# A change to a kernel

A Trainium2 kernel in raw Bass. Each change is traced through the code before it is run; then its result is given, and at the end why.

## The inputs

From the reference program:

~~~python
kernel_name = 'mk_vit_tower_d1_tok_img768_r4_b7b4ca'
~~~

The reference program's inputs, by name, type and shape:

~~~text
x: float32 [16, 3, 96, 96]
L0_tok_W: float32 [192, 768]
L0_tok_b: float32 [192]
L0_attn_w_in: float32 [192, 768]
L0_attn_b_in: float32 [768]
L0_attn_w_filt: float32 [64, 192]
L0_attn_b_filt: float32 [192]
L0_attn_w_short: float32 [192, 1, 3]
L0_attn_b_short: float32 [192]
L0_attn_w_out: float32 [192, 192]
L0_attn_b_out: float32 [192]
L0_ffn_router_w: float32 [192, 8]
L0_ffn_router_b: float32 [8]
L0_ffn_w1: float32 [8, 192, 288]
L0_ffn_b1: float32 [8, 288]
L0_ffn_w2: float32 [8, 288, 192]
L0_ffn_b2: float32 [8, 192]
~~~

## The kernel

This version passes the check below. Parts that the changes do not touch are left out, as marked.

~~~python
import math
import concourse.bass as bass
from concourse import mybir
from contextlib import ExitStack
D = 192
DA, DB = 128, 64
IMAGES, SEQ = 16, 36
TOK = IMAGES * SEQ
TT = [(s, min(128, TOK - s)) for s in range(0, TOK, 128)]
NT = len(TT)
PIX = 768
KP = PIX // 128
PAIRS = IMAGES // 2
PTOK = 2 * SEQ
POINTS = 54
PF = 2 * POINTS
HALF = TOK // 2
HIM = IMAGES // 2
TAPS = 64
E = 8
HID = 288
HC = E * HID // 128
GATE_COL = [(192, 128), (320, 128), (448, 128), (576, 128), (704, 64)]
P_BZA, P_BZB, P_BV1A, P_BV2A, P_BV2B, P_WSA, P_WSB, P_BSA, P_BSB, P_B1 = 0, 1, 2, 3, 4, 5, 8, 11, 12, 13
NPAR = P_B1 + HC
CHUNKS = [(0, 1), (2, 3, 4)]
EPS = 1e-5
LN2_STEPS = {0: 2, 1: 3, 3: 4}
ROUTE_STEP = 9
PIECES = 6
W1P = HC * 128 // PIECES
W2P = HC // PIECES
WARM = 11
RING = 5
TR2_BANK = (4, 2, 4, 5, 4)
G_LAG, DOWN_LAG = 1, 4
# ... lines 37 to 40 left out
def columns(pack):
    at, found = 0, {}
    for name, width in pack.items():
        found[name] = slice(at, at + width)
        at += width
    return found
def build(nc, xt, tokw, win, binx, rows128, rows65, rows108, late128, b2, w1, w2, c_sel, out):
    f32, f32r, u32 = mybir.dt.float32, mybir.dt.float32r, mybir.dt.uint32
    ALU, ACT, AX = mybir.AluOpType, mybir.ActivationFunctionType, mybir.AxisListType
    ctx = ExitStack()
    with ctx:
        def sb(name, shape, dt=f32):
            return ctx.enter_context(nc.sbuf_tensor(name, shape, dt))
        def sem(name):
            return ctx.enter_context(nc.semaphore(name))
# ... lines 56 to 72 left out
        inv_s = pk108[:, at["inv"]].rearrange("p (a t) -> p a t", a=2)
# ... lines 74 to 91 left out
        h_s = sb("h_s", [128, NT, D])
        hb_s = sb("hb_s", [128, NT, D])
        h2_s = sb("h2_s", [128, NT, D])
        o_s = h_s
        st = [sb(f"st{n}", [128, NT, 6]) for n in range(2)]
        mv = [sb(f"mv{n}", [128, NT, 2]) for n in range(2)]
        sd = [sb(f"sd{n}", [128, NT]) for n in range(2)]
        rs = [sb(f"rs{n}", [128, NT]) for n in range(2)]
        xn = sb("xn", [128, NT, 2 * DA])
        xt32 = sb("xt32", [128, 2, TOK])
        xth = sb("xth", [128, 2, TOK], f32r)
        xtl = sb("xtl", [128, TOK], f32r)
        spec_s = sb("spec_s", [PF, 2, D])
        xp_s = win_s[:PTOK + 1, :, :].rearrange("p a n -> p (a n)").rearrange("p (g d) -> p g d", d=D)
        p_s = [x_s[:PF, n * PAIRS * D:(n + 1) * PAIRS * D].rearrange("p (g d) -> p g d", d=D) for n in range(2)]
        zs_a = sb("zs_a", [DA, 2, HALF])
        zs_b = sb("zs_b", [128, 2, HALF])
        u_a = g_a = zs_a
        u_b = sb("u_b", [DB, 2, HALF])
        g_b = u_b
        xs_a = sb("xs_a", [DA, TOK])
        xs_b = sb("xs_b", [DB, TOK])
        yt_a = y_a = sb("y_a", [DA, TOK])
        yt_b = y_b = sb("y_b", [DB, TOK])
        lg = sb("lg", [128, NT, E])
        mx = sb("mx", [128, NT, E])
        ix = sb("ix", [128, NT, E], u32)
        ixf = sb("ixf", [128, NT, 2])
        dl = sb("dl", [128, NT, E])
        ex = sb("ex", [128, NT, E])
        m1 = sb("m1", [128, NT, E])
        m2 = sb("m2", [128, NT, E])
        mk = sb("mk", [128, NT, E])
        em = sb("em", [128, NT, E])
        se = sb("se", [128, NT])
        re = sb("re", [128, NT])
        gt = sb("gt", [128, NT, E])
        ghl = sb("ghl", [128, NT, 2 * E])
        gT = sb("gT", [2 * E, TOK], f32r)
        CW = max(sum(TT[t][1] for t in ts) for ts in CHUNKS)
        ge, gm = (x_s[:, n * RING * CW:(n + 1) * RING * CW].rearrange("p (r c) -> p r c", c=CW) for n in range(2))
        gmh = sb("gmh", [128, RING, CW], f32r)
        gml = sb("gml", [128, RING, CW], f32r)
        bank = [ctx.enter_context(nc.psum_tensor(f"bank{i}", [128, 512], f32)) for i in range(8)]
        ld_tokw, ld_win, ld_128, ld_65, ld_108, ld_late, ld_b2, ld_binx, ld_sel, stored = map(
            sem, ["ld_tokw", "ld_win", "ld_128", "ld_65", "ld_108", "ld_late", "ld_b2", "ld_binx", "ld_sel", "stored"])
        ld_w1, ld_w2 = ([sem(f"ld_{n}_{q}") for q in range(PIECES)] for n in ("w1", "w2"))
        ld_x = [sem(f"ld_x{t}") for t in range(NT)]
        tok_done, spec_mm, tr_done, px_done, fwd_done, gate_mm, inv_done, wo_done = map(
            sem, ["tok_done", "spec_mm", "tr_done", "px_done", "fwd_done", "gate_mm", "inv_done", "wo_done"])
        tr2_done, rt_done, gtr_done, up_done, gb_done, down_done, acc_done = map(
            sem, ["tr2_done", "rt_done", "gtr_done", "up_done", "gb_done", "down_done", "acc_done"])
        win_hi, w1_hi, w2_hi, sm_hi, win_lo, w1_lo, w2_lo, sm_lo = map(
            sem, ["win_hi", "w1_hi", "w2_hi", "sm_hi", "win_lo", "w1_lo", "w2_lo", "sm_lo"])
        idle_set, powers_set = sem("idle_set"), sem("powers_set")
        eps_set, lg_set, spec_ev, h_ready, hb_ready, h2_ready = map(
            sem, ["eps_set", "lg_set", "spec_ev", "h_ready", "hb_ready", "h2_ready"])
        xt_ready = sem("xt_ready")
        eps_added = [sem(f"eps_added{k}") for k in (1, 2)]
        stat, var_ready, sd_ready, rs_ready, xn_ready, hi_ready, split = (
            [sem(f"{n}{k}") for k in (1, 2)] for n in
            ("stat", "var_ready", "sd_ready", "rs_ready", "xn_ready", "hi_ready", "split"))
        px_ev, spec_mul, silu_done, gate_done, xs_mid, xs_step, y_done, yt_done = map(
            sem, ["px_ev", "spec_mul", "silu_done", "gate_done", "xs_mid", "xs_step", "y_done", "yt_done"])
        lg_ev, mx_ready, dl_ready, ix_ready, best, exp_done, sum_ready, ghl_ready, gT_ready = map(
            sem, ["lg_ev", "mx_ready", "dl_ready", "ix_ready", "best", "exp_done", "sum_ready", "ghl_ready", "gT_ready"])
        gelu_done, gm_done, gmh_done, gml_done, fin_done = map(
            sem, ["gelu_done", "gm_done", "gmh_done", "gml_done", "fin_done"])
        steps = [(c, j) for c in range(len(CHUNKS)) for j in range(HC)]
        NS = len(steps)
        def chunk_cols(c):
            s = TT[CHUNKS[c][0]][0]
            return s, sum(TT[t][1] for t in CHUNKS[c])
        def piece1(q):
            return stage[:, q, :].rearrange("p (a n) -> p a n", a=2)
        def piece2(q):
            return stage[:, q, :W2P * D].rearrange("p (j d) -> p j d", d=D)
        def transposed(b, rows):
            return bank[b][:, :256].rearrange("p (a c) -> p a c", a=2)[:, :, :rows]
        def tile_of(token):
            return token // 128
        block = ctx.enter_context(nc.Block())
        @block.sync
        def _(sp):
            def load_x(t):
                s, n = TT[t]
                sp.dma_start(x_s[:, KP * s:KP * (s + n)], xt[:, KP * s:KP * (s + n)]).then_inc(ld_x[t], 16)
            load_x(0)
            load_x(1)
            load_x(2)
            sp.dma_start(win_s[:, :, :], win).then_inc(ld_win, 16)
            load_x(3)
            load_x(4)
            for q in range(PIECES):
                sp.dma_start(stage[:, q, :], w1[:, q, :]).then_inc(ld_w1[q], 16)
            sp.wait_ge(win_lo, 2)
            sp.dma_start(xp_s[PTOK:PTOK + 1, :, :], binx.partition_broadcast(PAIRS).rearrange("(o g) d -> o g d", o=1)).then_inc(ld_binx, 16)
            for q in range(PIECES):
                sp.wait_ge(w1_lo, q + 1)
                sp.dma_start(stage[:, q, :W2P * D], w2[:, q, :]).then_inc(ld_w2[q], 16)
            for t, (s, n) in enumerate(TT):
                sp.wait_ge(fin_done, t + 1)
                sp.dma_start(out[s:s + n, :], o_s[:n, t, :]).then_inc(stored, 16)
            sp.wait_ge(stored, 16 * NT)
        @block.gpsimd
        def _(pool):
# ... lines 198 to 203 left out
            def low_w1(q):
                pool.wait_ge(w1_hi, q + 1)
                c = slice(q * W1P, (q + 1) * W1P)
                g.tensor_tensor(w1_l[:, :, c], piece1(q), w1_h[:, :, c].bitcast(f32), ALU.subtract).then_inc(w1_lo, 1)
            def low_w2(q):
                pool.wait_ge(w2_hi, q + 1)
                c = slice(q * W2P, (q + 1) * W2P)
                g.tensor_tensor(w2_l[:, c, :], piece2(q), w2_h[:, c, :].bitcast(f32), ALU.subtract).then_inc(w2_lo, 1)
            def with_bias(t):
                rows = TT[t][1]
                pool.wait_ge(h_ready, t + 1)
                g.tensor_tensor(hb_s[:rows, t, :], h_s[:rows, t, :], bout_s[:rows, :], ALU.add).then_inc(hb_ready, 1)
            for k in range(2):
                pool.wait_ge(win_hi, k + 1)
# ... lines 218 to 222 left out
            def inverse_deviation(n, t):
                rows = TT[t][1]
                pool.wait_ge(var_ready[n], t + 1)
                g.tensor_scalar(mv[n][:rows, t, 1:2], mv[n][:rows, t, 1:2], EPS, None, ALU.add).then_inc(eps_added[n], 1)
                pool.wait_ge(eps_added[n], 1 if n == 0 else t + 1)
                g.tensor_tensor(rs[n][:rows, t:t + 1], mv[n][:rows, t, 1:2], minus_half[:rows, :], ALU.pow).then_inc(rs_ready[n], 1)
            def exponentials(c):
                ts = CHUNKS[c]
                w = slice(ts[0], ts[-1] + 1)
                pool.wait_ge(dl_ready, c + 1)
                g.tensor_tensor(ex[:, w, :], euler[:, :len(ts) * E].rearrange("p (t e) -> p t e", e=E), dl[:, w, :], ALU.pow).then_inc(exp_done, 1)
# ... lines 234 to 259 left out
        def _(act):
# ... lines 261 to 265 left out
            act.dma_start(pkl[:, :], late128).then_inc(ld_late, 16)
            def cut_high(dst, src, done):
                nc.scalar.activation(dst, src, ACT.Copy).then_inc(done, 1)
            def deviation(t):
                rows = TT[t][1]
                act.wait_ge(var_ready[0], t + 1)
                nc.scalar.activation(sd[0][:rows, t:t + 1], mv[0][:rows, t, 1:2], ACT.Sqrt,
                                     bias=eps_s[:rows, :]).then_inc(sd_ready[0], 1)
            def high_w1(q):
                act.wait_ge(ld_w1[q], 16)
                cut_high(w1_h[:, :, q * W1P:(q + 1) * W1P], piece1(q), w1_hi)
            def high_w2(q):
                act.wait_ge(ld_w2[q], 16)
                cut_high(w2_h[:, q * W2P:(q + 1) * W2P, :], piece2(q), w2_hi)
            def cut_tile(n, t, done, b):
                s, rows = TT[t]
                act.wait_ge(done, t + 1)
                nc.scalar.activation(xth[:, :, s:s + rows], transposed(b, rows), ACT.Copy).then_inc(hi_ready[n], 1)
            def keep(t, b):
                s, rows = TT[t]
                nc.scalar.activation(xt32[:, :, s:s + rows], transposed(b, rows), ACT.Copy).then_inc(xt_ready, 1)
            tables = [ACT.Sqrt, ACT.Silu, ACT.Exp, ACT.Gelu]
            def load_table(function):
                nc.scalar.activation(scrap[:, tables.index(function)][:, None], eps_s[:, :], function)
            def filter_spectrum():
                act.wait_ge(spec_mm, 1)
                nc.scalar.activation(spec_s[:, :, :], bank[5][:PF, :2 * D].rearrange("p (a d) -> p a d", a=2),
                                     ACT.Copy).then_inc(spec_ev, 1)
            def exponentials(c):
                ts = CHUNKS[c]
                w = slice(ts[0], ts[-1] + 1)
                act.wait_ge(dl_ready, c + 1)
                nc.scalar.activation(ex[:, w, :], dl[:, w, :], ACT.Exp).then_inc(exp_done, 1)
# ... lines 299 to 321 left out
            def short_mid(h):
                act.wait_ge(xt_ready, (3, NT)[h])
                c = slice(h * HALF, (h + 1) * HALF)
                nc.scalar.activation(xs_a[:, c], xt32[:, 0, c], ACT.Identity, bias=par_s[:, P_BSA:P_BSA + 1],
                                     scale=par_s[:, P_WSA + 1:P_WSA + 2]).then_inc(xs_mid, 1)
                nc.scalar.activation(xs_b[:, c], xt32[0:DB, 1, c], ACT.Identity, bias=par_s[0:DB, P_BSB:P_BSB + 1],
                                     scale=par_s[0:DB, P_WSB + 1:P_WSB + 2]).then_inc(xs_mid, 1)
            def project(p):
                act.wait_ge(px_done, p + 1)
                nc.scalar.activation(xp_s[:PTOK, 2 * p:2 * p + 2, :], bank[4][:PTOK, :2 * D].rearrange("p (a d) -> p a d", a=2),
                                     ACT.Copy).then_inc(px_ev, 1)
            def silu_a(h):
                act.wait_ge(gate_mm, 5 * h + 1)
                nc.scalar.activation(zs_a[:, h, :], bank[6 + (5 * h) % 2][:, :HALF], ACT.Silu,
                                     bias=par_s[:, P_BZA:P_BZA + 1]).then_inc(silu_done, 1)
            def silu_b(h):
                act.wait_ge(gate_mm, 5 * h + 2)
                nc.scalar.activation(zs_b[64:128, h, :], bank[6 + (5 * h + 1) % 2][0:64, :HALF], ACT.Silu,
                                     bias=par_s[0:64, P_BZB:P_BZB + 1]).then_inc(silu_done, 1)
            project(0)
            cut_tile(0, 3, tr_done, 3)
# ... lines 343 to 369 left out
            def gelu(i):
                c, j = steps[i]
                w = chunk_cols(c)[1]
                act.wait_ge(up_done, i + 1)
                if i >= RING:
                    act.wait_ge(gm_done, i - RING + 1)
                nc.scalar.activation(ge[:, i % RING, :w], bank[6 + i % 2][:, :w], ACT.Gelu,
                                     bias=par_s[:, P_B1 + j:P_B1 + j + 1]).then_inc(gelu_done, 1)
            def high(i):
                w = chunk_cols(steps[i][0])[1]
                act.wait_ge(gm_done, i + 1)
                if i >= RING:
                    act.wait_ge(down_done, i - RING + 1)
                nc.scalar.activation(gmh[:, i % RING, :w], gm[:, i % RING, :w], ACT.Copy).then_inc(gmh_done, 1)
            for i in range(NS + 1):
                if i < NS:
                    gelu(i)
                if i >= 1:
                    high(i - 1)
                if i - 5 in LN2_STEPS:
                    t = LN2_STEPS[i - 5]
                    cut_tile(1, t, tr2_done, TR2_BANK[t])
        @block.vector
        def _(dve):
            v = nc.vector
            v.memset(idle[:, :], 0.0).then_inc(idle_set, 1)
            def stats(n, t, src):
                rows = TT[t][1]
                dve.wait_ge((h_ready, h2_ready)[n], t + 1)
                v.bn_stats(st[n][:rows, t, :], src[:rows, t, :]).then_inc(stat[n], 1)
                dve.wait_ge(stat[n], t + 1)
                v.bn_aggr(mv[n][:rows, t, :], st[n][:rows, t, :]).then_inc(var_ready[n], 1)
            def embed(t):
                rows = TT[t][1]
                dve.wait_ge(tok_done, t + 1)
                v.tensor_tensor(h_s[:rows, t, :], bank[t % 2][:rows, :D], tokb_s[:rows, :], ALU.add).then_inc(h_ready, 1)
                stats(0, t, h_s)
            def normalise(n, t, src):
                rows = TT[t][1]
                if n == 0 and t < NT - 1:
                    dve.wait_ge(sd_ready[0], t + 1)
                    v.reciprocal(rs[n][:rows, t:t + 1], sd[n][:rows, t:t + 1]).then_inc(rs_ready[n], 1)
                dve.wait_ge(rs_ready[n], t + 1)
                v.tensor_scalar(xn[:rows, t, :DA], src[:rows, t, :DA], mv[n][:rows, t, 0:1], rs[n][:rows, t:t + 1],
                                ALU.subtract, ALU.mult).then_inc(xn_ready[n], 1)
                v.tensor_scalar(xn[:rows, t, DA:].rearrange("p (a d) -> p a d", a=2),
                                src[:rows, t:t + 1, DA:].broadcast_to([rows, 2, DB]), mv[n][:rows, t, 0:1],
                                rs[n][:rows, t:t + 1], ALU.subtract, ALU.mult).then_inc(xn_ready[n], 1)
            def cut(n, t):
                s, rows = TT[t]
                c = slice(s, s + rows)
                dve.wait_ge(hi_ready[n], t + 1)
                if n == 0:
                    dve.wait_ge(xt_ready, t + 1)
                    src = xt32[:, :, c]
                else:
                    src = transposed(TR2_BANK[t], rows)
                v.tensor_tensor(xtl[:, c], src[:, 0], xth[:, 0, c].bitcast(f32), ALU.subtract).then_inc(split[n], 1)
                v.tensor_tensor(xth[64:128, 1, c], src[64:128, 1], xth[64:128, 1, c].bitcast(f32),
                                ALU.subtract).then_inc(split[n], 1)
            def spectrum(p):
                dve.wait_ge(fwd_done, p + 1)
                dve.wait_ge(spec_ev, 1)
                for k in range(2):
                    v.tensor_tensor(p_s[k][:, 2 * p:2 * p + 2, :], bank[5][:PF, :2 * D].rearrange("p (a d) -> p a d", a=2),
                                    spec_s[:, k:k + 1, :].broadcast_to([PF, 2, D]), ALU.mult).then_inc(spec_mul, 1)
            def short(h):
                im = slice(h * HIM, (h + 1) * HIM)
                for k, (xs, x, w) in enumerate(((xs_a, xt32[:, 0, :], P_WSA), (xs_b, xt32[0:DB, 1, :], P_WSB))):
                    rows = (DA, DB)[k]
                    xv = x.rearrange("p (b l) -> p b l", l=SEQ)[:, im, :]
                    sv = xs[:, :].rearrange("p (b l) -> p b l", l=SEQ)[:, im, :]
                    dve.wait_ge(xs_mid, 2 * h + k + 1)
                    v.scalar_tensor_tensor(sv[:, :, 1:], xv[:, :, :-1], par_s[0:rows, w:w + 1], sv[:, :, 1:],
                                           ALU.mult, ALU.add).then_inc(xs_step, 1)
                for k, (xs, x, w) in enumerate(((xs_a, xt32[:, 0, :], P_WSA), (xs_b, xt32[0:DB, 1, :], P_WSB))):
                    rows = (DA, DB)[k]
                    xv = x.rearrange("p (b l) -> p b l", l=SEQ)[:, im, :]
                    sv = xs[:, :].rearrange("p (b l) -> p b l", l=SEQ)[:, im, :]
                    dve.wait_ge(xs_step, 4 * h + k + 1)
                    v.scalar_tensor_tensor(sv[:, :, :-1], xv[:, :, 1:], par_s[0:rows, w + 2:w + 3], sv[:, :, :-1],
                                           ALU.mult, ALU.add).then_inc(xs_step, 1)
            def gate_bank(h, m):
                return bank[6 + (5 * h + m) % 2]
            def first_gate_b(h):
                dve.wait_ge(silu_done, 2 * h + 2)
                v.scalar_tensor_tensor(u_b[:, h, :], gate_bank(h, 1)[64:128, :HALF], par_s[64:128, P_BZB:P_BZB + 1],
                                       zs_b[64:128, h, :], ALU.add, ALU.mult).then_inc(gate_done, 1)
            def first_gate_a(h):
                dve.wait_ge(gate_mm, 5 * h + 3)
                v.scalar_tensor_tensor(u_a[:, h, :], gate_bank(h, 2)[:, :HALF], par_s[:, P_BV1A:P_BV1A + 1],
                                       zs_a[:, h, :], ALU.add, ALU.mult).then_inc(gate_done, 1)
            def second_gate_a(h):
                dve.wait_ge(gate_mm, 5 * h + 4)
                dve.wait_ge(gate_done, 4 * h + 2)
                v.scalar_tensor_tensor(g_a[:, h, :], gate_bank(h, 3)[:, :HALF], par_s[:, P_BV2A:P_BV2A + 1],
                                       u_a[:, h, :], ALU.add, ALU.mult).then_inc(gate_done, 1)
            def second_gate_b(h):
                dve.wait_ge(gate_mm, 5 * h + 5)
                v.scalar_tensor_tensor(g_b[:, h, :], gate_bank(h, 4)[0:DB, :HALF], par_s[0:DB, P_BV2B:P_BV2B + 1],
                                       u_b[:, h, :], ALU.add, ALU.mult).then_inc(gate_done, 1)
            def mix(h):
                c = slice(h * HALF, (h + 1) * HALF)
                dve.wait_ge(gate_done, 4 * h + 4)
                dve.wait_ge(xs_step, 4 * h + 4)
                for k, (y, yt, g, xs, r) in enumerate(((y_a, yt_a, g_a, xs_a, DA), (y_b, yt_b, g_b, xs_b, DB))):
                    dve.wait_ge(inv_done, 2 * h + k + 1)
                    v.tensor_tensor(y[:, c], bank[k][:r, :HALF], g[:, h, :], ALU.mult).then_inc(y_done, 1)
                    dve.wait_ge(y_done, 2 * h + k + 1)
                    v.tensor_tensor(yt[:, c], y[:, c], xs[:, c], ALU.add).then_inc(yt_done, 1)
            def residual(t):
                rows = TT[t][1]
                dve.wait_ge(wo_done, t + 1)
                dve.wait_ge(hb_ready, t + 1)
                v.tensor_tensor(h2_s[:rows, t, :], bank[2 + t % 2][:rows, :D], hb_s[:rows, t, :], ALU.add).then_inc(h2_ready, 1)
            def logits(c):
                ts = CHUNKS[c]
                n, w = len(ts), slice(ts[0], ts[-1] + 1)
                dve.wait_ge(lg_set, 1)
                dve.wait_ge(rt_done, c + 1)
                for t in ts:
                    rows = TT[t][1]
                    v.tensor_tensor(lg[:rows, t, :], bank[5][:rows, t * E:(t + 1) * E], rb_s[:rows, :], ALU.add).then_inc(lg_ev, 1)
                for t in ts:
                    dve.wait_ge(lg_ev, t + 1)
                    v.max(mx[:, t, :], lg[:, t, :]).then_inc(mx_ready, 1)
                dve.wait_ge(mx_ready, ts[-1] + 1)
                v.tensor_tensor(dl[:, w, :], lg[:, w, :], mx[:, w, 0:1].broadcast_to([128, n, E]), ALU.subtract).then_inc(dl_ready, 1)
                for t in ts:
                    last = v.max_index(ix[:, t, :], mx[:, t, :], lg[:, t, :])
                last.then_inc(ix_ready, 1)
                dve.wait_ge(ix_ready, 2 * c + 1)
                v.tensor_copy(ixf[:, w, :], ix[:, w, 0:2]).then_inc(ix_ready, 1)
                dve.wait_ge(ix_ready, 2 * c + 2)
                iota = iota_s[:, None, :].broadcast_to([128, n, E])
                v.tensor_tensor(m1[:, w, :], iota, ixf[:, w, 0:1].broadcast_to([128, n, E]), ALU.is_equal).then_inc(best, 1)
                v.tensor_tensor(m2[:, w, :], iota, ixf[:, w, 1:2].broadcast_to([128, n, E]), ALU.is_equal).then_inc(best, 1)
                dve.wait_ge(best, 4 * c + 2)
                v.tensor_tensor(mk[:, w, :], m1[:, w, :], m2[:, w, :], ALU.add).then_inc(best, 1)
            def gate_values(c):
                ts = CHUNKS[c]
                n, w = len(ts), slice(ts[0], ts[-1] + 1)
                dve.wait_ge(exp_done, c + 1)
                v.reduce_sum(se[:, w], ex[:, w, :], axis=AX.X).then_inc(sum_ready, 1)
                dve.wait_ge(best, 4 * c + 3)
                v.tensor_tensor(em[:, w, :], ex[:, w, :], mk[:, w, :], ALU.mult).then_inc(best, 1)
                dve.wait_ge(sum_ready, 2 * c + 1)
                v.reciprocal(re[:, w], se[:, w]).then_inc(sum_ready, 1)
                dve.wait_ge(best, 4 * c + 4)
                dve.wait_ge(sum_ready, 2 * c + 2)
                v.tensor_tensor(gt[:, w, :], em[:, w, :], re[:, w, None].broadcast_to([128, n, E]), ALU.mult).then_inc(ghl_ready, 1)
                dve.wait_ge(ghl_ready, 3 * c + 1)
                v.tensor_copy(ghl[:, w, 0:E].bitcast(f32r), gt[:, w, :]).then_inc(ghl_ready, 1)
                dve.wait_ge(ghl_ready, 3 * c + 2)
                v.tensor_tensor(ghl[:, w, E:2 * E], gt[:, w, :], ghl[:, w, 0:E], ALU.subtract).then_inc(ghl_ready, 1)
            def gates_down(c):
                s, cols = chunk_cols(c)
                dve.wait_ge(gtr_done, c + 1)
                v.tensor_copy(gT[:, s:s + cols], bank[5][:2 * E, :cols]).then_inc(gT_ready, 1)
            def weigh(i):
                w = chunk_cols(steps[i][0])[1]
                dve.wait_ge(gelu_done, i + 1)
                dve.wait_ge(gb_done, i + 1)
                v.tensor_tensor(gm[:, i % RING, :w], bank[i % 2][:, :w], ge[:, i % RING, :w], ALU.mult).then_inc(gm_done, 1)
            def low(i):
                w = chunk_cols(steps[i][0])[1]
                dve.wait_ge(gmh_done, i + 1)
                v.tensor_tensor(gml[:, i % RING, :w], gm[:, i % RING, :w], gmh[:, i % RING, :w].bitcast(f32),
                                ALU.subtract).then_inc(gml_done, 1)
            def finish(c):
                for k, t in enumerate(CHUNKS[c]):
                    rows = TT[t][1]
                    if k < len(CHUNKS[c]) - 1:
                        dve.wait_ge(acc_done, t + 1 - c)
                    else:
                        dve.wait_ge(down_done, (c + 1) * HC)
                    v.tensor_tensor(o_s[:rows, t, :], bank[2 + k][:rows, :D], h2_s[:rows, t, :], ALU.add).then_inc(fin_done, 1)
            dve.wait_ge(ld_128, 16)
            embed(0)
            normalise(0, 0, h_s)
            embed(1)
            normalise(0, 1, h_s)
            embed(2)
            cut(0, 0)
            normalise(0, 2, h_s)
            cut(0, 1)
            embed(3)
            cut(0, 2)
            normalise(0, 3, h_s)
            embed(4)
            normalise(0, 4, h_s)
            cut(0, 3)
            first_gate_b(0)
            spectrum(0)
            first_gate_a(0)
            second_gate_a(0)
            cut(0, 4)
            spectrum(1)
            second_gate_b(0)
            short(0)
            mix(0)
            first_gate_b(1)
            spectrum(2)
            residual(0)
            stats(1, 0, h2_s)
            residual(1)
            stats(1, 1, h2_s)
            normalise(1, 0, h2_s)
            first_gate_a(1)
            normalise(1, 1, h2_s)
            spectrum(3)
            second_gate_a(1)
            cut(1, 0)
            cut(1, 1)
            second_gate_b(1)
            logits(0)
            short(1)
            gate_values(0)
            mix(1)
            gates_down(0)
            residual(2)
            residual(3)
            residual(4)
            for i in range(NS + 1):
                if i < NS:
                    weigh(i)
                if i >= 1:
                    low(i - 1)
                if i in LN2_STEPS:
                    stats(1, LN2_STEPS[i], h2_s)
                if i - 1 in LN2_STEPS:
                    normalise(1, LN2_STEPS[i - 1], h2_s)
                if i - 4 in LN2_STEPS:
                    cut(1, LN2_STEPS[i - 4])
                if i == ROUTE_STEP:
                    logits(1)
                if i == ROUTE_STEP + 4:
                    gate_values(1)
                if i == ROUTE_STEP + 5:
                    gates_down(1)
                if i == HC + DOWN_LAG - G_LAG - 1:
                    finish(0)
            finish(1)
        @block.tensor
        def _(pe):
            mm = nc.tensor.matmul
            def five(dst, rows, cols, n, w_h, w_l, x_side, start=True, stop=True):
                terms = ((xth[:, 0], w_h[:, 0]), (xth[:, 0], w_l[:, 0]), (xtl, w_h[:, 0]),
                         (xth[:, 1], w_h[:, 1]), (xth[:, 1], w_l[:, 1]))
                for k, (x, w) in enumerate(terms):
                    a, b = x[:, rows], w[:, cols]
                    if x_side == "moving":
                        a, b = b, a
                    last = mm(dst, a, b, start=start and k == 0, stop=stop and k == len(terms) - 1)
                return last
            pe.wait_ge(idle_set, 1)
            for _ in range(WARM):
                mm(bank[7][:, :], idle[:, :128], idle[:, :], start=True, stop=True)
            def filter_spectrum():
                pe.wait_ge(ld_65, 16)
                for k in range(2):
                    last = mm(bank[5][:PF, k * D:(k + 1) * D], basis_s[:, k, :], waug_s, start=True, stop=True)
                last.then_inc(spec_mm, 1)
            def embed(t):
                s, n = TT[t]
                pe.wait_ge(ld_x[t], 16)
                if t >= 2:
                    pe.wait_ge(h_ready, t - 1)
                for k in range(KP):
                    last = mm(bank[t % 2][:n, :D], x_s[:, KP * s + k * n:KP * s + (k + 1) * n], tokw_s[:, k, :],
                              start=k == 0, stop=k == KP - 1)
                last.then_inc(tok_done, 1)
            def transpose(n, t, b, done):
                rows = TT[t][1]
                pe.wait_ge(xn_ready[n], 2 * t + 2)
                if n == 1 and t == 3:
                    pe.wait_ge(gT_ready, 1)
                if n == 1 and t == 0:
                    pe.wait_ge(px_ev, 4)
                if n == 0 and t >= 2:
                    pe.wait_ge(xt_ready, t - 1)
                if n == 1 and t == 1:
                    pe.wait_ge(h2_ready, 2)
                if n == 1 and t >= 2:
                    pe.wait_ge(split[1], 2 * (t - 1))
                dst = transposed(b, rows)
                nc.tensor.transpose(dst[:, 0], xn[:rows, t, 0:DA], ident_s[:rows, :rows])
                nc.tensor.transpose(dst[:, 1], xn[:rows, t, DA:], ident_s[:rows, :rows]).then_inc(done, 1)
            def project(p):
                pe.wait_ge(split[0], 2 * (tile_of((2 * p + 2) * PTOK - 1) + 1))
                if p == 0:
                    pe.wait_ge(win_lo, 2)
                else:
                    pe.wait_ge(px_ev, p)
                for q in range(2):
                    g = 2 * p + q
                    last = five(bank[4][:PTOK, q * D:(q + 1) * D], slice(g * PTOK, (g + 1) * PTOK), slice(0, D), 0,
                                win_h, win_l, "stationary")
                last.then_inc(px_done, 1)
            def forward(p):
                pe.wait_ge(px_ev, p + 1)
                if p == 0:
                    pe.wait_ge(ld_binx, 16)
                    pe.wait_ge(ld_108, 16)
                    pe.wait_ge(spec_ev, 1)
                else:
                    pe.wait_ge(spec_mul, 2 * p)
                mm(bank[5][:PF, :2 * D], fwd_s, xp_s[:, 2 * p:2 * p + 2, :], start=True, stop=True).then_inc(fwd_done, 1)
            def gate(h, m):
                i = 5 * h + m
                if m == 0:
                    pe.wait_ge(split[0], 2 * (tile_of((h + 1) * HALF - 1) + 1))
                if i == 0:
                    pe.wait_ge(win_lo, 2)
                if i >= 2:
                    j = i - 2
                    if j % 5 == 0:
                        pe.wait_ge(silu_done, 2 * (j // 5) + 1)
                    else:
                        pe.wait_ge(gate_done, 4 * (j // 5) + j % 5)
                c0, w = GATE_COL[m]
                five(bank[6 + i % 2][:w, :HALF], slice(h * HALF, (h + 1) * HALF), slice(c0, c0 + w), 0,
                     win_h, win_l, "moving").then_inc(gate_mm, 1)
            def inverse(h):
                pe.wait_ge(spec_mul, 4 * (h + 1))
                if h == 0:
                    pe.wait_ge(h_ready, NT)
                else:
                    pe.wait_ge(y_done, 2)
                for k, (d0, d1) in enumerate(((0, DA), (DA, D))):
                    for g in range(PAIRS // 2):
                        for part in range(2):
                            last = mm(bank[k][:d1 - d0, g * PTOK:(g + 1) * PTOK], p_s[part][:, h * PAIRS // 2 + g, d0:d1],
                                      inv_s[:, part, :], start=part == 0, stop=part == 1)
                    last.then_inc(inv_done, 1)
            def merge(t):
                s, n = TT[t]
                pe.wait_ge(yt_done, 2 * ((s + n - 1) // HALF + 1))
                if t == 2:
                    pe.wait_ge(split[1], 4)
                if t < 2:
                    pe.wait_ge(xt_ready, NT)
                    pe.wait_ge(ld_late, 16)
                else:
                    pe.wait_ge(h2_ready, t - 1)
                b = bank[2 + t % 2][:n, :D]
                mm(b, yt_a[:, s:s + n], woa_s, start=True, stop=False)
                mm(b, yt_b[:, s:s + n], wob_s, start=False, stop=True).then_inc(wo_done, 1)
            def logits(c):
                if c == 0:
                    pe.wait_ge(sm_lo, 2)
                    pe.wait_ge(spec_mul, 8)
                pe.wait_ge(split[1], 2 * (CHUNKS[c][-1] + 1))
                for t in CHUNKS[c]:
                    s, n = TT[t]
                    last = five(bank[5][:n, t * E:(t + 1) * E], slice(s, s + n), slice(0, E), 1, rw_h, rw_l, "stationary")
                last.then_inc(rt_done, 1)
            def gates_across(c):
                pe.wait_ge(ghl_ready, 3 * c + 3)
                s0 = chunk_cols(c)[0]
                for t in CHUNKS[c]:
                    s, n = TT[t]
                    last = nc.tensor.transpose(bank[5][:2 * E, s - s0:s - s0 + n], ghl[:n, t, :], ident_s[:n, :n])
                last.then_inc(gtr_done, 1)
            def up(i):
                c, j = steps[i]
                s, w = chunk_cols(c)
                if i == 0:
                    pe.wait_ge(gate_done, 8)
                if i >= 2:
                    pe.wait_ge(gelu_done, i - 1)
                if c == 0 and j % 3 == 0:
                    pe.wait_ge(w1_lo, j // 3 + 1)
                five(bank[6 + i % 2][:, :w], slice(s, s + w), slice(j * 128, (j + 1) * 128), 1, w1_h, w1_l,
                     "moving").then_inc(up_done, 1)
            def spread(i):
                c, j = steps[i]
                s, w = chunk_cols(c)
                if i == 0:
                    pe.wait_ge(ld_sel, 16)
                    pe.wait_ge(y_done, 4)
                if j == 0:
                    pe.wait_ge(gT_ready, c + 1)
                if i >= 2:
                    pe.wait_ge(gm_done, i - 1)
                mm(bank[i % 2][:, :w], sel_r[:, j * 128:(j + 1) * 128], gT[:, s:s + w], start=True,
                   stop=True).then_inc(gb_done, 1)
            def down(i):
                c, j = steps[i]
                s0 = chunk_cols(c)[0]
                pe.wait_ge(gmh_done, i + 1)
                pe.wait_ge(gml_done, i + 1)
                if c == 0 and j % 3 == 0:
                    pe.wait_ge(w2_lo, j // 3 + 1)
                if j == 0:
                    if c == 0:
                        pe.wait_ge(h2_ready, NT)
                    else:
                        pe.wait_ge(fin_done, len(CHUNKS[0]))
                r = i % RING
                for k, t in enumerate(CHUNKS[c]):
                    s, n = TT[t]
                    acc = bank[2 + k][:n, :D]
                    rows = slice(s - s0, s - s0 + n)
                    if j == 0:
                        mm(acc, gT[:, s:s + n], b2_h[:, :], start=True, stop=False)
                        mm(acc, gT[:, s:s + n], b2_l[:, :], start=False, stop=False)
                    mm(acc, gmh[:, r, rows], w2_h[:, j, :], start=False, stop=False)
                    mm(acc, gmh[:, r, rows], w2_l[:, j, :], start=False, stop=False)
                    last = mm(acc, gml[:, r, rows], w2_h[:, j, :], start=False, stop=j == HC - 1)
                    if j == HC - 1 and k < len(CHUNKS[c]) - 1:
                        last.then_inc(acc_done, 1)
                last.then_inc(down_done, 1)
            pe.wait_ge(ld_tokw, 16)
            embed(0)
            embed(1)
            embed(2)
            pe.wait_ge(ld_128, 16)
            transpose(0, 0, 2, tr_done)
            filter_spectrum()
            transpose(0, 1, 3, tr_done)
            embed(3)
            transpose(0, 2, 2, tr_done)
            embed(4)
            project(0)
            gate(0, 0)
            transpose(0, 3, 3, tr_done)
            gate(0, 1)
            project(1)
            transpose(0, 4, 2, tr_done)
            forward(0)
            gate(0, 2)
            gate(0, 3)
            forward(1)
            gate(0, 4)
            project(2)
            gate(1, 0)
            inverse(0)
            forward(2)
            gate(1, 1)
            project(3)
            merge(0)
            merge(1)
            gate(1, 2)
            gate(1, 3)
            forward(3)
            transpose(1, 0, TR2_BANK[0], tr2_done)
            gate(1, 4)
            transpose(1, 1, TR2_BANK[1], tr2_done)
            logits(0)
            inverse(1)
            gates_across(0)
            for i in range(NS + DOWN_LAG):
                if i < NS:
                    up(i)
                if i == 1:
                    merge(2)
                    merge(3)
                    merge(4)
                if 0 <= i - G_LAG < NS:
                    spread(i - G_LAG)
                if i >= DOWN_LAG:
                    down(i - DOWN_LAG)
                if i - 4 in LN2_STEPS:
                    t = LN2_STEPS[i - 4]
                    transpose(1, t, TR2_BANK[t], tr2_done)
                if i == ROUTE_STEP:
                    logits(1)
                if i == ROUTE_STEP + 6:
                    gates_across(1)
def constants():
    import numpy as np
# ... lines 842 to 849 left out
    basis = np.concatenate([basis, basis], 1).transpose(2, 0, 1)
    fwd = np.zeros((PTOK + 1, PF))
    inv = np.zeros((PF, 2, PTOK))
    theta = turn * np.outer(f_all, k - SEQ // 2)
    weight = np.where((f_all == 0) | (f_all == POINTS // 2), 1.0, 2.0)[:, None] / POINTS
# ... lines 855 to 857 left out
    for b in range(2):
        rows, cols = slice(b * SEQ, (b + 1) * SEQ), slice(b * POINTS, (b + 1) * POINTS)
        fwd[rows, cols] = trig.T
        inv[cols, 0, rows] = first
        inv[cols, 1, rows] = second
    fwd[PTOK] = fwd.sum(0)
    expert = np.arange(HC * 128) // HID
    sel = np.tile((np.arange(E)[:, None] == expert[None, :]), (2, 1))
    made = dict(basis=basis.reshape(TAPS + 1, -1), fwd=fwd, inv=inv.reshape(PF, -1), ident=np.eye(128),
                iota=np.tile(np.arange(E), (128, 1)), sel=sel)
    return {n: np.ascontiguousarray(a, dtype=np.float32) for n, a in made.items()}
def kernel(x, L0_tok_W, L0_tok_b, L0_attn_w_in, L0_attn_b_in, L0_attn_w_filt, L0_attn_b_filt,
# ... lines 870 to 874 left out
    def split_rows(w, twice):
        return w[:DA], np.concatenate([w[DA:], w[DA:]]) if twice else w[DA:]
# ... lines 877 to 899 left out
    def pack(rows, layout, **parts):
        assert {n: p.shape[1] for n, p in parts.items()} == layout, (rows, layout)
        return np.concatenate([np.pad(p, ((0, rows - len(p)), (0, 0))) for p in parts.values()], 1)
    def all_rows(row):
        return np.tile(row, (128, 1))
# ... lines 905 to 916 left out
    args = [nc.dram_tensor(k, v.shape, mybir.dt.from_np(v.dtype), kind="ExternalInput").ap() for k, v in arrays.items()]
    out = nc.dram_tensor("out", (TOK, D), mybir.dt.float32, kind="ExternalOutput").ap()
# ... lines 919 to 922 left out
~~~

## The check

Each version is built for the chip and then run in the instruction-level simulator with its race detector on. The run must end, and the outputs must be finite and agree with the reference within bounds. A version can fail by a data race, a semaphore race, a deadlock, NaN or inf, wrong values, a read of memory that it has not written, or a refusal by the build. The simulator fills memory that was never written with NaN and refuses most reads of bytes that still belong to an earlier tile.

## Change 1, to the kernel above

~~~diff
--- before.py
+++ after.py
@@ -137,8 +137,8 @@
             sem, ["ld_tokw", "ld_win", "ld_128", "ld_65", "ld_108", "ld_late", "ld_b2", "ld_binx", "ld_sel", "stored"])
         ld_w1, ld_w2 = ([sem(f"ld_{n}_{q}") for q in range(PIECES)] for n in ("w1", "w2"))
         ld_x = [sem(f"ld_x{t}") for t in range(NT)]
-        tok_done, spec_mm, tr_done, px_done, fwd_done, gate_mm, inv_done, wo_done = map(
-            sem, ["tok_done", "spec_mm", "tr_done", "px_done", "fwd_done", "gate_mm", "inv_done", "wo_done"])
+        tok_done, spec_mm, tr_done, px_done, fwd_done, gate_mm, wo_done = map(
+            sem, ["tok_done", "spec_mm", "tr_done", "px_done", "fwd_done", "gate_mm", "wo_done"])
         tr2_done, rt_done, gtr_done, up_done, gb_done, down_done, acc_done = map(
             sem, ["tr2_done", "rt_done", "gtr_done", "up_done", "gb_done", "down_done", "acc_done"])
         win_hi, w1_hi, w2_hi, sm_hi, win_lo, w1_lo, w2_lo, sm_lo = map(
@@ -151,8 +151,9 @@
         stat, var_ready, sd_ready, rs_ready, xn_ready, hi_ready, split = (
             [sem(f"{n}{k}") for k in (1, 2)] for n in
             ("stat", "var_ready", "sd_ready", "rs_ready", "xn_ready", "hi_ready", "split"))
-        px_ev, spec_mul, silu_done, gate_done, xs_mid, xs_step, y_done, yt_done = map(
-            sem, ["px_ev", "spec_mul", "silu_done", "gate_done", "xs_mid", "xs_step", "y_done", "yt_done"])
+        px_ev, spec_mul, silu_done, gate_done, xs_mid, xs_step, yt_done = map(
+            sem, ["px_ev", "spec_mul", "silu_done", "gate_done", "xs_mid", "xs_step", "yt_done"])
+        inv_done, y_done = ([sem(f"{n}_{k}") for k in "ab"] for n in ("inv_done", "y_done"))
         lg_ev, mx_ready, dl_ready, ix_ready, best, exp_done, sum_ready, ghl_ready, gT_ready = map(
             sem, ["lg_ev", "mx_ready", "dl_ready", "ix_ready", "best", "exp_done", "sum_ready", "ghl_ready", "gT_ready"])
         gelu_done, gm_done, gmh_done, gml_done, fin_done = map(
@@ -393,17 +394,20 @@
         def _(dve):
             v = nc.vector
             v.memset(idle[:, :], 0.0).then_inc(idle_set, 1)
-            def stats(n, t, src):
-                rows = TT[t][1]
-                dve.wait_ge((h_ready, h2_ready)[n], t + 1)
-                v.bn_stats(st[n][:rows, t, :], src[:rows, t, :]).then_inc(stat[n], 1)
-                dve.wait_ge(stat[n], t + 1)
-                v.bn_aggr(mv[n][:rows, t, :], st[n][:rows, t, :]).then_inc(var_ready[n], 1)
+            def stats(n, tiles, src):
+                for t in tiles:
+                    rows = TT[t][1]
+                    dve.wait_ge((h_ready, h2_ready)[n], t + 1)
+                    v.bn_stats(st[n][:rows, t, :], src[:rows, t, :]).then_inc(stat[n], 1)
+                for t in tiles:
+                    rows = TT[t][1]
+                    dve.wait_ge(stat[n], t + 1)
+                    v.bn_aggr(mv[n][:rows, t, :], st[n][:rows, t, :]).then_inc(var_ready[n], 1)
             def embed(t):
                 rows = TT[t][1]
                 dve.wait_ge(tok_done, t + 1)
                 v.tensor_tensor(h_s[:rows, t, :], bank[t % 2][:rows, :D], tokb_s[:rows, :], ALU.add).then_inc(h_ready, 1)
-                stats(0, t, h_s)
+                stats(0, (t,), h_s)
             def normalise(n, t, src):
                 rows = TT[t][1]
                 if n == 0 and t < NT - 1:
@@ -473,9 +477,9 @@
                 dve.wait_ge(gate_done, 4 * h + 4)
                 dve.wait_ge(xs_step, 4 * h + 4)
                 for k, (y, yt, g, xs, r) in enumerate(((y_a, yt_a, g_a, xs_a, DA), (y_b, yt_b, g_b, xs_b, DB))):
-                    dve.wait_ge(inv_done, 2 * h + k + 1)
-                    v.tensor_tensor(y[:, c], bank[k][:r, :HALF], g[:, h, :], ALU.mult).then_inc(y_done, 1)
-                    dve.wait_ge(y_done, 2 * h + k + 1)
+                    dve.wait_ge(inv_done[k], h + 1)
+                    v.tensor_tensor(y[:, c], bank[k][:r, :HALF], g[:, h, :], ALU.mult).then_inc(y_done[k], 1)
+                    dve.wait_ge(y_done[k], h + 1)
                     v.tensor_tensor(yt[:, c], y[:, c], xs[:, c], ALU.add).then_inc(yt_done, 1)
             def residual(t):
                 rows = TT[t][1]
@@ -568,14 +572,13 @@
             second_gate_b(0)
             short(0)
             mix(0)
+            spectrum(2)
             first_gate_b(1)
-            spectrum(2)
             residual(0)
-            stats(1, 0, h2_s)
             residual(1)
-            stats(1, 1, h2_s)
+            stats(1, CHUNKS[0], h2_s)
+            first_gate_a(1)
             normalise(1, 0, h2_s)
-            first_gate_a(1)
             normalise(1, 1, h2_s)
             spectrum(3)
             second_gate_a(1)
@@ -583,8 +586,8 @@
             cut(1, 1)
             second_gate_b(1)
             logits(0)
+            gate_values(0)
             short(1)
-            gate_values(0)
             mix(1)
             gates_down(0)
             residual(2)
@@ -596,7 +599,7 @@
                 if i >= 1:
                     low(i - 1)
                 if i in LN2_STEPS:
-                    stats(1, LN2_STEPS[i], h2_s)
+                    stats(1, (LN2_STEPS[i],), h2_s)
                 if i - 1 in LN2_STEPS:
                     normalise(1, LN2_STEPS[i - 1], h2_s)
                 if i - 4 in LN2_STEPS:
@@ -690,18 +693,18 @@
                 c0, w = GATE_COL[m]
                 five(bank[6 + i % 2][:w, :HALF], slice(h * HALF, (h + 1) * HALF), slice(c0, c0 + w), 0,
                      win_h, win_l, "moving").then_inc(gate_mm, 1)
-            def inverse(h):
+            def inverse(h, k):
                 pe.wait_ge(spec_mul, 4 * (h + 1))
                 if h == 0:
                     pe.wait_ge(h_ready, NT)
                 else:
-                    pe.wait_ge(y_done, 2)
-                for k, (d0, d1) in enumerate(((0, DA), (DA, D))):
-                    for g in range(PAIRS // 2):
-                        for part in range(2):
-                            last = mm(bank[k][:d1 - d0, g * PTOK:(g + 1) * PTOK], p_s[part][:, h * PAIRS // 2 + g, d0:d1],
-                                      inv_s[:, part, :], start=part == 0, stop=part == 1)
-                    last.then_inc(inv_done, 1)
+                    pe.wait_ge(y_done[k], 1)
+                d0, d1 = ((0, DA), (DA, D))[k]
+                for g in range(PAIRS // 2):
+                    for part in range(2):
+                        last = mm(bank[k][:d1 - d0, g * PTOK:(g + 1) * PTOK], p_s[part][:, h * PAIRS // 2 + g, d0:d1],
+                                  inv_s[:, part, :], start=part == 0, stop=part == 1)
+                last.then_inc(inv_done[k], 1)
             def merge(t):
                 s, n = TT[t]
                 pe.wait_ge(yt_done, 2 * ((s + n - 1) // HALF + 1))
@@ -747,7 +750,8 @@
                 s, w = chunk_cols(c)
                 if i == 0:
                     pe.wait_ge(ld_sel, 16)
-                    pe.wait_ge(y_done, 4)
+                    for k in range(2):
+                        pe.wait_ge(y_done[k], 2)
                 if j == 0:
                     pe.wait_ge(gT_ready, c + 1)
                 if i >= 2:
@@ -804,20 +808,22 @@
             gate(0, 4)
             project(2)
             gate(1, 0)
-            inverse(0)
+            inverse(0, 0)
+            inverse(0, 1)
             forward(2)
             gate(1, 1)
             project(3)
             merge(0)
             merge(1)
+            forward(3)
             gate(1, 2)
             gate(1, 3)
-            forward(3)
+            gate(1, 4)
             transpose(1, 0, TR2_BANK[0], tr2_done)
-            gate(1, 4)
             transpose(1, 1, TR2_BANK[1], tr2_done)
+            inverse(1, 1)
             logits(0)
-            inverse(1)
+            inverse(1, 0)
             gates_across(0)
             for i in range(NS + DOWN_LAG):
                 if i < NS:
~~~

### Trace

1. The diff, in order.
- Semaphores: `inv_done` and `y_done` become two-element lists.
- `stats(n, tiles, src)`: all `bn_stats`, then all `bn_aggr`; touches `st`, `mv`, `stat`, `var_ready`.
- `mix`: waits and increments on `inv_done[k]`, `y_done[k]`; banks 0 and 1.
- Vector order: `spectrum(2)` ahead of `first_gate_b(1)`; both residuals before `stats(1, CHUNKS[0], h2_s)`; `first_gate_a(1)` ahead of `normalise(1, 0, h2_s)`; `gate_values(0)` ahead of `short(1)`; one-tuple for the loop `stats`.
- `inverse(h, k)` handles one bank.
- `spread(0)` waits on both `y_done[k]`.
- Tensor order: `forward(3)` ahead of `gate(1, 2)`, `gate(1, 4)` ahead of `transpose(1, 0)`, `inverse(1, 1)` before and `inverse(1, 0)` after `logits(0)`.

2. Split counters. `inverse(0, 0)` brings `inv_done[0]` to 1 and `inverse(0, 1)` brings `inv_done[1]` to 1. `mix(0)` waits `h + 1` = 1 on each. At h=1 each reaches 2, and `mix(1)` waits for 2. `y_done[k]` is 1 after `mix(0)` and 2 after `mix(1)`. Could inverse order matter, since (1,1) comes before (1,0)? With one counter it would, but `dve.wait_ge(inv_done[k], h + 1)` names the bank. The inner `dve.wait_ge(y_done[k], h + 1)` still covers the in-place read of `y` for `yt`, a same-engine read after write that the Trainium skill's Vector page says needs a semaphore. No old scalar use of either name remains in the printed code; two more semaphores make about a hundred in all, below the 256 on the core, of which some are reserved.

3. Banks 0 and 1. `inverse(1, 1)` overwrites bank 1, last read by `mix(0)` k=1; `pe.wait_ge(y_done[k], 1)` with k=1 orders that. `inverse(1, 0)` overwrites bank 0 behind `y_done[0]` 1. Then `spread(0)` writes bank 0 and `spread(1)` bank 1, both behind the two waits for 2 in `spread(0)`. Each k writes four 72-column groups, 288 columns, start and stop on the two parts of a group; no group is left open across `logits(0)`, which writes bank 5 anyway. Closed.

4. `p_s` bytes. `spectrum(2)` writes pairs 4 and 5 while `inverse(0, k)` reads pairs 0..3, disjoint. `inverse(1, k)` reads pairs 4..7 behind `spec_mul` 8. `ge` and `gm` alias `x_s`. Could `gelu(0)` overwrite pairs while `inverse(1, 0)` reads? `gelu(0)` waits `up_done` 1, and `up(0)` is issued after `inverse(1, 0)`; matmuls complete in program order per the PSUM page of the Trainium skill. `weigh(0)` follows `gelu_done` 1.

5. Bank 5. `forward(3)` moves earlier but keeps `spec_mul` 6, reached by both products of `spectrum(2)`, so the bank has been read. `fwd_done` 4 then feeds `spectrum(3)`. `logits(0)` keeps `spec_mul` 8. `gates_across(0)` overwrites the logits after `ghl_ready` 3, which follows the Vector waits on `lg_ev` 1 and 2. Ordered.

6. Gate banks for h=1. Indices are 5..9, banks 7, 6, 7, 6, 7. `gate(1, 2)` (i=7) waits `silu_done` 3, the read of bank 7. `gate(1, 3)` (i=8) waits `gate_done` 5 from `first_gate_b(1)`, the read of bank 6. `gate(1, 4)` (i=9) waits `gate_done` 6 from `first_gate_a(1)`, the read of bank 7. Vector order of the four products is still b, a, second a, second b, so the counts 5, 6, 7, 8 keep their meaning.

7. Does the new order cycle? Vector after `mix(0)`: `spectrum(2)` needs `forward(2)`, issued after the h=0 inverses. `first_gate_b(1)` needs `gate(1, 1)`, which waits `gate_done` 4, already passed. Residuals need `merge(0)`, `merge(1)`: `yt_done` 2 from `mix(0)`. Then `first_gate_a(1)` needs `gate_mm` 8, thus `forward(3)` ahead of it: `px_ev` 4 and `spec_mul` 6, both independent of anything later on Vector. `gate(1, 4)` needs `first_gate_a(1)`, which precedes the normalises. The transposes need `xn_ready[1]` 2 and 4. `second_gate_b(1)` needs `gate_mm` 10, issued before the transposes. No cycle in printed lines.

8. The ACT order in lines 343-369 is left out. Could ACT place `project(3)` after something needing `gate(1, 2)` or later? ACT's printed gate waits reach only `gate_mm` 7, and `cut_tile(1, 0)` depends on a transpose that itself waits `px_ev` 4, so it cannot precede `project(3)` in passing code. That closes without the missing lines.

9. The Pool order in lines 234-259 is partly left out. `var_ready[1]` 1 now follows `residual(1)`, which needs `hb_ready` 2. A Pool queue with `inverse_deviation(1, 0)` ahead of `with_bias(1)` would stick; no printed line shows such an order, and `with_bias` itself waits only on `h_ready`. This stays a residual uncertainty.

10. `stats(1, (0, 1))`: `bn_stats` raises `stat[1]` to 1 and 2; `bn_aggr` 0 waits 1, `bn_aggr` 1 waits 2. Pool may add EPS in `mv[1][:, 0, 1]` while `bn_aggr` writes tile 1; disjoint. Loop calls give 3, 4, 5 with tiles 2, 3, 4.

11. `xth` and `xtl`. `cut_tile(1, 0)` and `cut_tile(1, 1)` overwrite columns 0..255, while `gate(1, *)` reads 288..575. Later transposes only widen that distance. Bank 4 for `transpose(1, 0)` is guarded by `px_ev` 4, bank 2 for `transpose(1, 1)` by `h2_ready` 2.

12. The tail. `logits(0)` on PE needs `split[1]` 4 from the cuts, before Vector's `logits(0)`. `inverse(1, 1)` ahead of it needs only earlier results. `gate_values(0)` waits `exp_done` 1, driven by `dl_ready` 1 on whichever engine runs `exponentials(0)`; neither needs `short(1)`. `short(1)` waits `xs_mid` 3 and 4, and `short_mid(1)` itself waits only on `xt_ready`. `mix(1)` then waits `inverse(1, 0)`, which PE reaches without Vector's later work. `gates_down(0)` follows `gates_across(0)`. No loop. `ghl`, `em`, `re` are written earlier but before their first readers, with waits kept.

13. No fault is found. The riskiest access is the early `inverse(1, 1)` write to bank 1, closed by `pe.wait_ge(y_done[k], 1)`; the remaining doubt is the unseen Pool order. A pass is forecast.

Verdict before the run: it passes the check (chance of passing: 91 in 100).

### Result

The version passed the check.

## Why change 1 passed

A near version failed with a data race:

~~~text
PsumBankConflict: PSUM bank conflict (core 0): DVE READ(bank0) and the earlier PE WRITE(bank0) both use PSUM bank 0, partitions 0-31, and nothing orders them: the earlier instruction is PE instruction #197 and engine DVE is only synchronized with PE instructions through #189.
Prior Instruction I-1216 :  PE Matmult out=[dt.float32@bank0_set+216:[[512, 128], [1, 72]]] in=[dt.float32@pk108_set+180:[[252, 108], [1, 72]], dt.float32@x_s_set+2880:[[3456, 108], [1, 128]]] start_tensor_calc=False stop_tensor_calc=True tile_size=(128, 128) tile_position=(0, 0)  update:S[inv_done]++1
[cut]
~~~

From that version to this one (the hunks that bear on the fault; 4 others are left out):

~~~diff
--- before.py
+++ after.py
@@ -152,6 +152,7 @@
             [sem(f"{n}{k}") for k in (1, 2)] for n in
             ("stat", "var_ready", "sd_ready", "rs_ready", "xn_ready", "hi_ready", "split"))
-        px_ev, spec_mul, silu_done, gate_done, xs_mid, xs_step, y_done, yt_done = map(
-            sem, ["px_ev", "spec_mul", "silu_done", "gate_done", "xs_mid", "xs_step", "y_done", "yt_done"])
+        px_ev, spec_mul, silu_done, gate_done, xs_mid, xs_step, yt_done = map(
+            sem, ["px_ev", "spec_mul", "silu_done", "gate_done", "xs_mid", "xs_step", "yt_done"])
+        inv_done, y_done = ([sem(f"{n}_{k}") for k in "ab"] for n in ("inv_done", "y_done"))
         lg_ev, mx_ready, dl_ready, ix_ready, best, exp_done, sum_ready, ghl_ready, gT_ready = map(
             sem, ["lg_ev", "mx_ready", "dl_ready", "ix_ready", "best", "exp_done", "sum_ready", "ghl_ready", "gT_ready"])
@@ -477,7 +478,7 @@
                 dve.wait_ge(xs_step, 4 * h + 4)
                 for k, (y, yt, g, xs, r) in enumerate(((y_a, yt_a, g_a, xs_a, DA), (y_b, yt_b, g_b, xs_b, DB))):
-                    dve.wait_ge(inv_done, 2 * h + k + 1)
-                    v.tensor_tensor(y[:, c], bank[k][:r, :HALF], g[:, h, :], ALU.mult).then_inc(y_done, 1)
-                    dve.wait_ge(y_done, 2 * h + k + 1)
+                    dve.wait_ge(inv_done[k], h + 1)
+                    v.tensor_tensor(y[:, c], bank[k][:r, :HALF], g[:, h, :], ALU.mult).then_inc(y_done[k], 1)
+                    dve.wait_ge(y_done[k], h + 1)
                     v.tensor_tensor(yt[:, c], y[:, c], xs[:, c], ALU.add).then_inc(yt_done, 1)
             def residual(t):
@@ -704,5 +705,5 @@
                         last = mm(bank[k][:d1 - d0, g * PTOK:(g + 1) * PTOK], p_s[part][:, h * PAIRS // 2 + g, d0:d1],
                                   inv_s[:, part, :], start=part == 0, stop=part == 1)
-                last.then_inc(inv_done, 1)
+                last.then_inc(inv_done[k], 1)
             def merge(t):
                 s, n = TT[t]
~~~

The easiest place to break is `mix(1)`. The PE now issues `inverse(1, 1)`, then `logits(0)`, then `inverse(1, 0)`, so bank 1 is filled before bank 0, while `mix` still reads bank 0 first.

The near version kept one `inv_done`. The h=0 inverses leave it at 2, and `inverse(1, 1)` raises it to 3. That meets `dve.wait_ge(inv_done, 2 * h + k + 1)` for h=1, k=0, although bank 0 is not yet written.

The message names the pair: a DVE read of bank 0 against PE #197, which updates `inv_done`. Its output offset 216 is group 3. Its input offset 2880 is 1536 + 7·192, pair 7, so it is the last matmul of `inverse(1, 0)`. Sync through #189 falls eight matmuls short, exactly one inverse. Likely #189 is the last matmul of `logits(0)`, seen through `rt_done`.

Here `last.then_inc(inv_done[k], 1)` and `dve.wait_ge(inv_done[k], h + 1)` tie each wait to its own bank: `inv_done[0]` reaches 2 only after `inverse(1, 0)`. The deciding rule comes from the code: a count on a shared semaphore identifies a producer only if the increments arrive in the order the wait assumes. The PSUM page adds that two engines on one bank and quadrant must be kept apart by semaphores.

On a chip. No chip run of this version is shown, and a pass in the simulator leaves that open.

The trace in hindsight. The forecast was right. Step 2 decided it: it asked whether (1,1) ahead of (1,0) could mislead a single counter, and closed that with the per-bank wait, exactly where the near version failed. It did not work out the value 3 that the shared counter would have reached. Step 11 has one false sentence: later transposes do not widen the column distance, since tile 2 covers columns 256..383 and overlaps the 288..575 that `gate(1, *)` reads. What keeps that access safe is order: the PE issues `transpose(1, 2)` after every `gate(1, *)`, and `cut_tile(1, 2)` waits for that transpose through `tr2_done`. Step 9 rested on left-out Pool lines, and step 8 argued around left-out ACT lines. The pass settles both doubts: the run ended, so neither unseen queue order forms a cycle with the new Vector and PE orders.

To carry over. When producers that increment one counting semaphore are reordered, recompute for each wait which producer supplies the final count. If the consumer's order differs from the issue order, check that each bank has its own counter, or that each wait's count is reached only after its own bank's producer.
